# A change to a kernel

A Trainium2 kernel in Tile. Each change is traced through the code before it is run; then its result is given, and at the end why.

## The reference

~~~python
import numpy as np
import jax
import jax.numpy as jnp
def _softmax(x, axis=-1):
    return jax.nn.softmax(x, axis=axis)
def _gelu(x):
    return jax.nn.gelu(x, approximate=True)
def _silu(x):
    return jax.nn.silu(x)
def _sigmoid(x):
    return jax.nn.sigmoid(x)
def _layernorm(x, axis=-1, eps=1e-05):
    m = jnp.mean(x, axis=axis, keepdims=True)
    v = jnp.var(x, axis=axis, keepdims=True)
    return (x - m) / jnp.sqrt(v + eps)
def _scatter_add(tgt, idx, src, axis=0):
    return tgt.at[idx].add(src)
def _segment_sum(src, seg, n):
    return jax.ops.segment_sum(src, seg, n)
kernel_name = 'mk_macaron_d1_jaxref_r4_257eb4'
def setup_inputs(seed: int=0):
    np.random.seed(seed)
    _w = jnp.asarray
    def _L0_attn_setup():
        import jax, jax.numpy as jnp
        import numpy as np
        MASK_VAL = -1000000000.0
        D_MODEL = 256
        N_HEADS = 16
        key = jax.random.key(seed)
        ks = jax.random.split(key, 7)
        b, n, d = (2, 512, D_MODEL)
        def xavier(k, shape):
            fan_in, fan_out = (shape[1], shape[0])
            lim = float(np.sqrt(6.0 / (fan_in + fan_out)))
            return jax.random.uniform(k, shape, jnp.float32, -lim, lim)
        return {'x': jax.random.normal(ks[0], (b, n, d), jnp.float32), 'Wq': xavier(ks[1], (d, d)), 'bq': jnp.zeros((d,), jnp.float32), 'Wkv': xavier(ks[2], (2 * d, d)), 'bkv': jnp.zeros((2 * d,), jnp.float32), 'Wo': xavier(ks[3], (d, d)), 'bo': jnp.zeros((d,), jnp.float32)}
    _L0_attn_in = _L0_attn_setup()
    def _L0_ffn_setup():
        import jax, jax.numpy as jnp
        import numpy as np
        CAPACITY_FACTOR = 1.25
        key = jax.random.key(seed)
        ks = jax.random.split(key, 6)
        B, S, H, E = (4, 1024, 256, 8)
        scale = 1.0 / np.sqrt(H)
        return {'tokens': jax.random.normal(ks[0], (B, S, H), dtype=jnp.float32), 'gate_w': jax.random.normal(ks[1], (E, H), dtype=jnp.float32) * scale, 'w1': jax.random.normal(ks[2], (E, H, H), dtype=jnp.float32) * scale, 'b1': jax.random.normal(ks[3], (E, H), dtype=jnp.float32) * 0.01, 'w2': jax.random.normal(ks[4], (E, H, H), dtype=jnp.float32) * scale, 'b2': jax.random.normal(ks[5], (E, H), dtype=jnp.float32) * 0.01}
    _L0_ffn_in = _L0_ffn_setup()
    _d = {'L0_attn_x': _L0_attn_in['x'], 'L0_attn_Wq': _L0_attn_in['Wq'], 'L0_attn_bq': _L0_attn_in['bq'], 'L0_attn_Wkv': _L0_attn_in['Wkv'], 'L0_attn_bkv': _L0_attn_in['bkv'], 'L0_attn_Wo': _L0_attn_in['Wo'], 'L0_attn_bo': _L0_attn_in['bo'], 'L0_ffn_gate_w': _L0_ffn_in['gate_w'], 'L0_ffn_w1': _L0_ffn_in['w1'], 'L0_ffn_b1': _L0_ffn_in['b1'], 'L0_ffn_w2': _L0_ffn_in['w2'], 'L0_ffn_b2': _L0_ffn_in['b2']}
    _x0 = _d['L0_attn_x']
    _d['L0_attn_x'] = jax.random.normal(jax.random.fold_in(jax.random.key(seed), 1), (8, 1024, 256), dtype=_x0.dtype)
    del _x0
    return _d
def reference(L0_attn_x, L0_attn_Wq, L0_attn_bq, L0_attn_Wkv, L0_attn_bkv, L0_attn_Wo, L0_attn_bo, L0_ffn_gate_w, L0_ffn_w1, L0_ffn_b1, L0_ffn_w2, L0_ffn_b2):
    def _L0_attn_ref(x, Wq, bq, Wkv, bkv, Wo, bo):
        import jax, jax.numpy as jnp
        import numpy as np
        MASK_VAL = -1000000000.0
        D_MODEL = 256
        N_HEADS = 16
        b, n, d = x.shape
        h = N_HEADS
        hd = d // h
        scale = hd ** (-0.5)
        q = x @ Wq.T + bq
        kv = x @ Wkv.T + bkv
        k, v = jnp.split(kv, 2, axis=-1)
        def to_heads(t):
            return t.reshape(b, n, h, hd).transpose(0, 2, 1, 3)
        q, k, v = (to_heads(q), to_heads(k), to_heads(v))
        dots = jnp.einsum('bhid,bhjd->bhij', q * scale, k)
        causal = jnp.triu(jnp.ones((n, n), bool), k=1)
        dots = jnp.where(causal, MASK_VAL, dots)
        attn = jax.nn.softmax(dots, axis=-1)
        out = jnp.einsum('bhij,bhjd->bhid', attn, v)
        out = out.transpose(0, 2, 1, 3).reshape(b, n, d)
        return out @ Wo.T + bo
    def _L0_ffn_ref(tokens, gate_w, w1, b1, w2, b2):
        import jax, jax.numpy as jnp
        import numpy as np
        CAPACITY_FACTOR = 1.25
        B, S, H = tokens.shape
        E = gate_w.shape[0]
        N = B * S
        cap = int(CAPACITY_FACTOR * N / E)
        x = tokens.reshape(N, H)
        probs = jax.nn.softmax(x @ gate_w.T, axis=-1)
        top2_w, top2_idx = jax.lax.top_k(probs, 2)
        a_e = top2_idx.reshape(-1)
        a_w = top2_w.reshape(-1)
        tok_id = jnp.arange(2 * N) // 2
        counts = jnp.bincount(a_e, length=E)
        keep = counts <= cap
        valid = keep[a_e]
        onehot = jax.nn.one_hot(a_e, E, dtype=jnp.int32)
        pos = jnp.take_along_axis(jnp.cumsum(onehot, axis=0) - 1, a_e[:, None], axis=1)[:, 0]
        p = jnp.where(valid, jnp.minimum(pos, cap - 1), cap)
        x_a = x[tok_id]
        buf = jnp.zeros((E, cap + 1, H), dtype=x.dtype).at[a_e, p].set(x_a)
        h = jax.nn.silu(jnp.einsum('ech,efh->ecf', buf, w1) + b1[:, None, :])
        y = jnp.einsum('ecf,egf->ecg', h, w2) + b2[:, None, :]
        contrib = y[a_e, p] * (a_w * valid.astype(x.dtype))[:, None]
        out = contrib.reshape(N, 2, H).sum(axis=1)
        return out.reshape(B, S, H)
    x = L0_attn_x
    x = x + 0.5 * _L0_ffn_ref(_layernorm(x, axis=-1), L0_ffn_gate_w, L0_ffn_w1, L0_ffn_b1, L0_ffn_w2, L0_ffn_b2)
    x = x + _L0_attn_ref(_layernorm(x, axis=-1), L0_attn_Wq, L0_attn_bq, L0_attn_Wkv, L0_attn_bkv, L0_attn_Wo, L0_attn_bo)
    x = x + 0.5 * _L0_ffn_ref(_layernorm(x, axis=-1), L0_ffn_gate_w, L0_ffn_w1, L0_ffn_b1, L0_ffn_w2, L0_ffn_b2)
    return x
_drawn_inputs = setup_inputs
def setup_inputs(seed=0):
    import zlib
    import numpy as np
    out = dict(_drawn_inputs(seed))
    spreads = {'L0_attn_bq': (0.0, 0.8), 'L0_attn_bkv': (0.0, 0.1), 'L0_attn_bo': (0.0, 0.1)}
    factors = {}
    for name, (base, spread) in spreads.items():
        noise = np.random.default_rng([zlib.crc32(name.encode()), seed]).standard_normal(out[name].shape)
        drawn = base * np.exp(spread * noise) if base else spread * noise
        out[name] = jnp.asarray(drawn.astype(out[name].dtype))
    for name, factor in factors.items():
        out[name] = (out[name] * factor).astype(out[name].dtype)
    return out
~~~

## The kernel

This version passes the check below. Parts that the changes do not touch are left out, as marked.

~~~python
from collections import deque
from contextlib import ExitStack
from types import SimpleNamespace
import concourse.bass as bass
import concourse.tile as tile
from concourse import mybir
from concourse.masks import make_causal_mask, make_identity, make_upper_triangular
from concourse._compat import with_exitstack
F32 = mybir.dt.float32
F32R = mybir.dt.float32r
BF16 = mybir.dt.bfloat16
I32 = mybir.dt.int32
AF = mybir.ActivationFunctionType
ALU = mybir.AluOpType
AX = mybir.AxisListType
PSUM = bass.MemoryType.PSUM
DRAM = bass.MemoryType.DRAM
P = 128
EPS = 1e-5
MASK = -1e30
LOWEST = -3e38
# ... lines 22 to 39 left out
):
# ... lines 41 to 54 left out
    on = SimpleNamespace(tensor=nc.tensor, vector=nc.vector, scalar=nc.scalar, gpsimd=nc.gpsimd, sync=nc.sync)
    NOSYNC = mybir.DependencyInfo(mybir.DependencyClass.NoSync, mybir.DependencyReason.DATA)
    const = ctx.enter_context(tc.tile_pool(name="const", bufs=1))
# ... lines 58 to 67 left out
    def ffn_banks(stack, what):
        for tag, bufs in (("wide", 2), ("acc", 2), ("mm", 2)):
            banks[tag] = stack.enter_context(tc.tile_pool(name=f"ps_{tag}_{what}", bufs=bufs, space=PSUM))
# ... lines 71 to 83 left out
    nc.gpsimd.iota(iota_e, pattern=[[1, E]], base=0, channel_multiplier=0, allow_small_or_imprecise_dtypes=True)
    eye = const.tile([P, 2, P], BF16, name="eye")
    above = const.tile([P, 2, P], BF16, name="above")
    for t, op, fill in ((eye, ALU.not_equal, 1.0), (above, ALU.is_ge, MASK)):
        nc.gpsimd.memset(t, 0.0)
        for h in range(2):
            for c in range(2):
                part = t[64 * h : 64 * h + 64, c, :]
                nc.gpsimd.affine_select(
                    out=part, in_=part, pattern=[[-1, P]], compare_op=op, fill=fill, base=64 * c, channel_multiplier=1
                )
    takes = []
    for pr in range(2):
        rows = const.tile([P, 1], F32, name=f"rows{pr}")
        nc.gpsimd.memset(rows, 0.0)
        for k in range(2):
            for h in range(2):
                nc.gpsimd.affine_select(
                    out=rows, in_=rows, pattern=[[0, 1]], compare_op=ALU.not_equal, fill=1.0,
                    base=-(64 * h + 2 * pr + k), channel_multiplier=1,
                )
        take_m = const.tile([P, P], F32R, name=f"take{pr}")
        nc.vector.tensor_copy(take_m, rows.to_broadcast([P, P]))
        takes.append(take_m)
# ... lines 108 to 119 left out
    def weights(pool, bank, transpose, matmul):
# ... lines 121 to 132 left out
        on.vector.tensor_scalar(bqT, bqT, QSCALE, None, ALU.mult)
# ... lines 134 to 208 left out
    def ln_apply(dst, xb, j, mv, r):
        on.vector.tensor_scalar(dst, xb[:, j, :], mv[:, j, 0:1], r, ALU.subtract, ALU.mult)
    def choose(rp, tag, n, lg):
        def new(name, shape=(P, n, E), dt=F32):
            return rp.tile(list(shape), dt, tag=f"{name}{n}", name=f"{name}_{tag}")
        def over_e(a):
            return a.unsqueeze(2).to_broadcast([P, n, E])
        mx = new("mx", (P, n))
        on.vector.tensor_reduce(mx, lg, AX.X, ALU.max)
        lc = new("lc")
        on.vector.tensor_tensor(lc, lg, over_e(mx), ALU.subtract)
        prob = new("prob")
        on.scalar.activation(prob, lc, AF.Exp)
        sm = new("sm", (P, n))
        on.vector.tensor_reduce(sm, prob, AX.X, ALU.add)
        on.vector.reciprocal(sm, sm)
        on.vector.tensor_tensor(prob, prob, over_e(sm), ALU.mult)
        yield
        key = new("key")
        on.vector.tensor_scalar(key, prob, TINY, 1.0, ALU.is_ge, ALU.subtract)
        on.vector.scalar_tensor_tensor(key, key, 1e30, lc, ALU.mult, ALU.min)
        ohs = []
        for k in range(2):
            best = new("best", (P, n))
            on.vector.tensor_reduce(best, key, AX.X, ALU.max)
            cand = new("cand")
            on.vector.tensor_tensor(cand, key, over_e(best), ALU.is_equal)
            on.vector.scalar_tensor_tensor(
                cand, cand, -100.0, iota_e.unsqueeze(1).to_broadcast([P, n, E]), ALU.mult, ALU.add
            )
            first = new("first", (P, n))
            on.vector.tensor_reduce(first, cand, AX.X, ALU.min)
            oh = new(f"oh{k}")
            on.vector.tensor_tensor(oh, cand, over_e(first), ALU.is_equal)
            if k == 0:
                on.vector.scalar_tensor_tensor(key, oh, -1e32, key, ALU.mult, ALU.add)
            ohs.append(oh)
# ... lines 246 to 249 left out
    def run(steps):
        while True:
            try:
                next(steps)
# ... lines 254 to 259 left out
    def any_kept(layer, tally, ps):
# ... lines 261 to 264 left out
        nc.vector.tensor_reduce(counts, ps[:, : TB * E].rearrange("p (t e) -> p e t", e=E), AX.X, ALU.add)
        nc.vector.tensor_scalar(counts, counts, float(CAP), None, ALU.is_le)
        some = route.tile([P, 1], F32, tag=f"some{layer}", name=f"some{layer}")
        nc.vector.tensor_reduce(some, counts, AX.X, ALU.max)
# ... lines 269 to 273 left out
    def routing(layer, logits, wts, slots, idx):
        with tc.tile_pool(name=f"rt{layer}", bufs=1) as rp:
            def new(name, shape=(P, NT, E), dt=F32, bufs=None):
                return rp.tile(list(shape), dt, tag=name, name=f"{name}_{layer}", bufs=bufs)
# ... lines 278 to 282 left out
            def iota(name, n, step=1, channel=0):
                t = new(name, (P, n))
                nc.gpsimd.iota(
                    t, pattern=[[step, n]], base=0, channel_multiplier=channel, allow_small_or_imprecise_dtypes=True
# ... lines 287 to 290 left out
            flat = both.rearrange("p t e -> p (t e)")
            pb = mm(f"pb{layer}")
            nc.tensor.matmul(pb, lhsT=before, rhs=flat, start=True, stop=True)
            pt = mm(f"ptot{layer}")
            nc.tensor.matmul(pt, lhsT=ones, rhs=flat, start=True, stop=True)
# ... lines 296 to 301 left out
            nc.vector.tensor_tensor_scan(
# ... lines 303 to 306 left out
                ALU.mult,
# ... lines 308 to 310 left out
            nc.vector.tensor_tensor(pos, incl, tot, ALU.subtract)
# ... lines 312 to 317 left out
            nc.vector.scalar_tensor_tensor(prob, prob, 0.5, over_t(kept), ALU.mult, ALU.mult)
            for k in range(2):
                pick = new("pick", bufs=2)
                nc.vector.tensor_tensor(pick, ohs[k], slot, ALU.mult)
                pick1 = new("pick1", (P, NT), bufs=2)
                nc.vector.tensor_reduce(pick1, pick, AX.X, ALU.add)
                nc.vector.tensor_copy(slots[k], pick1)
                pick = new("pick", bufs=2)
                nc.vector.tensor_tensor(pick, ohs[k], prob, ALU.mult)
                nc.vector.tensor_reduce(wts[k], pick, AX.X, ALU.add)
# ... lines 328 to 338 left out
            nc.vector.tensor_tensor(
                mt, both.rearrange("p t e -> p e t"), tok.unsqueeze(1).to_broadcast([P, E, NT]), ALU.mult
# ... lines 341 to 344 left out
            for e in range(E):
# ... lines 346 to 352 left out
                nc.gpsimd.tensor_tensor(
                    oh_hi, oh_hi, mt[:, e, :].unsqueeze(2).to_broadcast([P, NT, ST]), ALU.mult
# ... lines 355 to 378 left out
    def experts(layer, w1T, w2T, b1T, xn_d, y_d, idx):
        with tc.tile_pool(name=f"ex{layer}", bufs=2) as ep:
# ... lines 381 to 385 left out
            for e in range(E):
                for s0 in range(0, ST, 4):
                    n = min(4, ST - s0)
                    w = n * P
                    tag = f"{layer}_{e}_{s0}"
                    xgT = ep.tile([P, DC, 512], F32, tag="xgT", name=f"xgT{tag}")
                    for j in range(0, n, 2):
                        pt = mm(f"ptx{tag}_{j}")
                        for i in range(2):
                            s = s0 + j + i
                            xg = ep.tile([P, D], F32, tag="xg", name=f"xg{layer}_{e}_{s}", bufs=8)
# ... lines 397 to 425 left out
                    for j in range(0, n, 2):
                        py = acc(f"py{tag}_{j}")
# ... lines 428 to 446 left out
    def gather_rows(what, t, pool, y_d, slots):
        rows = []
        for k in range(2):
            yg = pool.tile([P, D], F32, tag="yg", name=f"yg{what}_{t}_{k}", bufs=6)
# ... lines 451 to 457 left out
            rows.append(yg)
        return rows
    def add_rows(rows, t, xj, wts):
        for k in range(2):
            nc.vector.scalar_tensor_tensor(xj, rows[k], wts[k][:, t : t + 1], xj, ALU.mult, ALU.add)
    def feed_forward(layer, logits, src, dst):
        stack = ExitStack()
        with stack:
            ffn_banks(stack, f"ffn{layer}")
            wpool = stack.enter_context(tc.tile_pool(name=f"wexp{layer}", bufs=1))
            wts = [wpool.tile([P, NT], F32, name=f"wt{k}_{layer}") for k in range(2)]
            slots = [wpool.tile([P, NT], I32, name=f"slot{k}_{layer}") for k in range(2)]
# ... lines 470 to 480 left out
            for b in range(B):
                xb = x_tile(b, src[b], f"n{layer}")
                st, mv = ln_tiles(f"n{layer}_{b}")
                for j in range(TB):
                    ln_stats(xb, j, st, mv)
                rstd = ln_rstd(mv, f"n{layer}_{b}")[1]
                for j in range(TB):
                    xn = norm.tile([P, D], F32, tag="xn", name=f"xn_n{layer}_{b}_{j}", bufs=4)
# ... lines 489 to 499 left out
    def attention(run_no, src, dst, gate0, logits, tally):
        NU = B * NG
        VW = HD + 1
        FILLS = 3
        stack = ExitStack()
        with stack:
            ps_pair = stack.enter_context(tc.tile_pool(name=f"ps_pair{run_no}", bufs=3, space=PSUM))
            ps_sum = stack.enter_context(tc.tile_pool(name=f"ps_sum{run_no}", bufs=1, space=PSUM))
            ps_bank = stack.enter_context(tc.tile_pool(name=f"ps_bank{run_no}", bufs=1, space=PSUM))
            fixed = stack.enter_context(tc.tile_pool(name=f"fixed{run_no}", bufs=1))
            ap = stack.enter_context(tc.tile_pool(name=f"attn{run_no}", bufs=2))
            ap_route = stack.enter_context(tc.tile_pool(name=f"attn_route{run_no}", bufs=1))
            passing = stack.enter_context(tc.tile_pool(name=f"passing{run_no}", bufs=2, space=DRAM))
# ... lines 513 to 525 left out
            for what in ("tensor", "vector", "scalar", "gpsimd", "sync"):
                setattr(on, what, Lane(getattr(nc, what), what))
            def pair(name):
                return ps_pair.tile([P, 2, 512], F32, tag="pair", name=name)
            spare = [True, 0]
            def bank(name):
                if spare[0]:
                    spare[1] += 1
                    if spare[1] % 2:
                        return ps_sum.tile([P, 512], F32, tag="sum", name=name)
                return ps_bank.tile([P, 512], F32, tag="bank", name=name)
            def matmul(out, lhsT, rhs, start=True, stop=True):
                on.tensor.matmul(out, lhsT=lhsT, rhs=rhs, start=start, stop=stop)
            def transpose(out, in_, n=P):
                on.tensor.transpose(out, in_, ident[:n, :n])
            def product(out, lhsT, rhs, start=True, stop=True):
                for r in range(0, P, 32):
                    matmul(out[r : r + 32], lhsT[:, r : r + 32], rhs, start, stop)
            xbs, xnTs, xns, lns, bases, ons = {}, {}, {}, {}, {}, {}
# ... lines 545 to 550 stand in the diff
                n = TB // 2
                for j in range(0, TB, n):
                    on.sync.dma_start(
                        out=xbs[b][:, j : j + n], in_=src[b, j * P : (j + n) * P].rearrange("(j p) d -> p j d", p=P)
                    )
                    yield 10
            def normed(b, jj):
                mv, ve, rstd = lns[b]
                for j in (2 * jj, 2 * jj + 1):
                    xn = xns[b, j] = norm.tile([P, D], F32, tag="xn", name=f"xn_a{b}_{j}", bufs=4)
                    ln_apply(xn, xbs[b], j, mv, rstd[:, j : j + 1])
                if b:
                    biased(b, jj)
            def biased(b, jj):
                part = xbs[b][:, 2 * jj : 2 * jj + 2, :]
                on.gpsimd.tensor_tensor(part, part, bo_all.unsqueeze(1).to_broadcast([P, 2, D]), ALU.add)
            def biased_late(b):
                for jj in range(TB // 2):
# ... lines 569 to 581 left out
            def enter(b):
                xnT = xnTs[b] = ap.tile([P, DC, S], F32, tag="xnT", name=f"xnT{b}", bufs=1)
                for jj in range(TB // 2):
                    pt = bank(f"pta{b}_{jj}")
                    for i in range(2):
                        xn = xns.pop((b, 2 * jj + i))
# ... lines 588 to 599 left out
            def project(b, gp):
                xnT = xnTs[b]
                parts = parts_d[b, gp] = passing.tile([2, 8, 4, HD, S], F32, tag=f"parts{gp}", name=f"parts{b}_{gp}")
                for s0 in range(0, S, 512):
                    for t, (wT, bT, scale) in enumerate(((wqT, bqT, QSCALE), (wkT, bkT, 1.0))):
                        pq = bank(f"pq{b}_{gp}_{s0}_{t}")
                        for o in (0, 256):
                            for c in range(DC):
                                product(
                                    pq[:, o : o + 256],
                                    wT[:, c, gp * P : (gp + 1) * P],
# ... lines 611 to 616 left out
                        whole = ap.tile([P, 512], F32, tag="whole", name=f"whole{b}_{gp}_{s0}_{t}")
                        high = ap.tile([P, 512], F32R, tag="high", name=f"high{b}_{gp}_{s0}_{t}", bufs=3)
                        low = ap.tile([P, 512], F32R, tag="low", name=f"low{b}_{gp}_{s0}_{t}", bufs=3)
                        on.scalar.activation(whole, pq, AF.Identity, bias=bT[:, gp : gp + 1], scale=scale)
                        on.scalar.copy(high, whole)
                        on.gpsimd.tensor_tensor(low.bitcast(F32), whole, high.bitcast(F32), ALU.subtract)
                        for c in range(4):
                            part = (high, low)[c // 2 if t else c % 2]
                            on.sync.dma_start(out=parts[t, :, c, :, s0 : s0 + 512], in_=part.bitcast(F32))
                        yield
            def fetch(u, s0=0, w=S, lag=8):
                b, g = divmod(u, NG)
                gp, k = divmod(g, 2)
                for pr in range(2):
                    for t in range(2):
                        h = 4 * k + 2 * pr
                        on.sync.dma_start(
                            out=qks[u % 3][:, t, pr, s0 : s0 + w].bitcast(F32),
                            in_=parts_d[b, gp][t, h : h + 2].rearrange("h c d s -> (h c d) s")[:, s0 : s0 + w],
                        )
                        yield lag
            def values_of(b):
                xb, xnT = xbs[b], xnTs[b]
                lg = (
                    gate0[0][:, b * TB : (b + 1) * TB, :]
                    if gate0 is not None
                    else ap_route.tile([P, TB, E], F32, tag="lg", name=f"lg{b}")
                )
                for j in range(TB):
                    pv = bank(f"pv{b}_{j}")
# ... lines 647 to 661 left out
                    yield
                mv, ve, rstd = lns.pop(b)
                base = bases[b] = ap_route.tile([P, TB, E], F32, tag="base", name=f"base{b}", bufs=3)
                scaled = ap_route.tile([P, TB, E], F32, tag="scaled", name=f"scaled{b}")
                def over_e(a):
                    return a.unsqueeze(2).to_broadcast([P, TB, E])
                def over_t(a):
                    return a.unsqueeze(1).to_broadcast([P, TB, E])
                std = norm.tile([P, TB], F32, tag="std", name=f"std{b}")
                on.gpsimd.tensor_tensor(std, ve, rstd, ALU.mult)
                on.gpsimd.tensor_tensor(base, over_e(mv[:, :, 0]), over_t(gate_sum), ALU.mult)
                on.gpsimd.tensor_tensor(scaled, lg, over_e(std), ALU.mult)
                on.gpsimd.tensor_tensor(base, base, scaled, ALU.add)
                on.gpsimd.tensor_tensor(base, base, over_t(gate_off), ALU.add)
            def gate_first(b):
                if gate0 is not None:
                    lg = gate0[0][:, b * TB : (b + 1) * TB, :]
                    both = (yield from choose(ap_route, f"f{b}", TB, lg))[2]
# ... lines 680 to 729 stand in the diff
                    for h in range(2):
                        on.sync.dma_start(
                            out=negs[u % 2][hf][64 * h : 64 * h + 4].bitcast(F32), in_=rows[4 * h : 4 * h + 4]
                        )
                return steps, settle
            owed = deque()
            count = [0]
            def e_steps(u):
# ... lines 738 to 784 stand in the diff
                    for h in range(4):
                        r = 32 * h
                        v0 = (4 * g + h) * VW
# ... lines 788 to 798 stand in the diff
                        on.scalar.copy(att, pav.pop(hf))
                        if u + 1 == NU:
                            last_rows(b, hf, att)
                            return
                        on.sync.dma_start(
                            out=sums_d[b].rearrange("h r s -> (h r) s")[g * P : (g + 1) * P, hf * 512 : hf * 512 + 512],
                            in_=att,
# ... lines 806 to 815 stand in the diff
                    ons[b] = ap.tile([P, DC, S], F32, tag="on", name=f"on{b}", bufs=1)
                s = slice(512 * hf, 512 * hf + 512)
                m = n * HD
                heads = sums_d[b][8 * gp : 8 * gp + n, :, s]
                row = ons[b][:m, gp, s]
                few = ap.tile([P, 32], F32, tag="few", name=f"few{b}_{gp}_{hf}")
                on.sync.dma_start(out=few[:m], in_=heads[:, HD, :].rearrange("h (k s) -> h k s", s=32))
                on.sync.dma_start(out=row, in_=heads[:, :HD])
                yield lags[0]
                on.vector.reciprocal(few[:m], few[:m])
                yield lags[1]
                inv = passing.tile([8, 512], F32, tag="inv", name=f"inv{b}_{gp}_{hf}")
                on.sync.dma_start(out=inv[:n].rearrange("h (k s) -> h k s", s=32), in_=few[:m])
                yield lags[2]
                rs = ap.tile([P, 512], F32, tag="rs", name=f"rs{b}_{gp}_{hf}")
                on.sync.dma_start(out=rs[:m], in_=inv[:n].unsqueeze(1).to_broadcast([n, HD, 512]))
                yield lags[3]
                on.gpsimd.tensor_tensor(row, row, rs[:m], ALU.mult)
                yield 1
            def last_rows(b, hf, att):
                work.append(turned_rows(b, hf, att))
                work.append(leave(b, range(4 * hf, 4 * hf + 4)))
            def turned_rows(b, hf, att):
                po = bank(f"po{hf}")
                for j in range(4):
                    transpose(po[:, j * P : (j + 1) * P], att[:, j * P : (j + 1) * P])
                rs = ap.tile([P, 4, 4], F32, tag="last_rs", name=f"last_rs{hf}")
                heads = po.rearrange("p (j h r) -> p j h r", h=4, r=32)
                on.vector.reciprocal(rs, heads[:, :, :, HD])
                rows = last_on[0]
                on.vector.tensor_tensor(
                    rows[:, :, P // 2 :].rearrange("p j (h r) -> p j h r", r=HD),
                    heads[:, :, :, :HD],
                    rs.unsqueeze(3).to_broadcast([P, 4, 4, HD]),
                    ALU.mult,
                )
# ... lines 852 to 858 left out
            def leave(b, tiles=range(TB)):
# ... lines 860 to 864 left out
                for j in tiles:
                    px = bank(f"px{b}_{j}")
# ... lines 867 to 883 left out
                    if j + 1 == TB:
# ... lines 885 to 887 left out
                        xbs.pop(b)
                        bases.pop(b)
                        ons.pop(b)
                    yield
            def regate(b):
                st, mv = gate_lns.pop(b)
# ... lines 894 to 897 left out
                on.gpsimd.tensor_tensor(
# ... lines 899 to 901 left out
                    ALU.mult,
                )
                on.gpsimd.tensor_tensor(lg, lg, mean, ALU.subtract)
                on.gpsimd.tensor_tensor(lg, lg, rstd.unsqueeze(2).to_broadcast([P, TB, E]), ALU.mult)
# ... lines 906 to 909 left out
            def drain(work):
                for _ in work:
                    pass
            def take(works):
                while works:
                    try:
                        next(works[0])
                        return
                    except StopIteration:
                        works.popleft()
            drain(read(0))
            turning = weights(ap, bank, transpose, matmul) if gate0 is not None else iter(())
            next(turning, None)
            next(turning, None)
            drain(prepare(0))
            entering = enter(0)
            next(entering)
            next(entering)
            projecting = project(0, 0)
            for _ in range(8):
                next(projecting)
            drain(fetch(0, 0, 512))
            drain(entering)
            drain(projecting)
            drain(fetch(0, 512, 512))
            for pair_of in negs:
                for t in pair_of:
# ... lines 937 to 942 stand in the diff
            side = deque([iter([None] * 12), biased_late(0), prepare(1)])
            timed = []
            behind = [0.0]
            last_on = []
            def gap(rate):
                n = 0
                most = 2 if len(owed) > 2 else 1
                while owed and n < most and owed[0][0] <= count[0]:
                    owed.popleft()[1]()
                    n += 1
                behind[0] += rate
                while behind[0] >= 1:
# ... lines 955 to 961 stand in the diff
                        lag = next(entry[1], None)
# ... lines 963 to 980 stand in the diff
                            work.append(leave(b - 1))
                        work += [project(b + 1, 1), values_of(b + 1)]
                    if b:
                        start(divide(b - 1, 1, 0), 4)
                        start(divide(b - 1, 1, 1), 8)
                    side.append(gate_first(b))
                elif g == 1 and b + 1 == B:
                    work.append(leave(b - 1))
                elif g == 2:
                    if b + 2 < B:
                        start(read(b + 2), 30)
                    if b + 1 == B:
                        start(divide(b, 0, 0), 12)
                        start(divide(b, 0, 1), 16)
                        start(divide(b, 1, 0, 4, (8, 1, 6, 8)), 30)
                elif g == 3:
                    if b:
                        side.append(regate(b - 1))
                    if b + 1 < B:
                        start(divide(b, 0, 0), 8)
                        start(divide(b, 0, 1), 20)
                    if b + 2 < B:
                        side.append(prepare(b + 2))
                    if b + 1 == B:
# ... lines 1005 to 1011 stand in the diff
                    start(fetch(2, lag=5), 26)
                elif u >= 0 and u + 2 < NU:
                    start(fetch(u + 2), 8)
                ms, settle = m_steps(u + 1) if u + 1 < NU else (None, None)
# ... lines 1016 to 1023 stand in the diff
                            continue
                        due()
                        steps[k]()
# ... lines 1027 to 1034 stand in the diff
                    while side:
                        drain(side.popleft())
            while owed:
                owed.popleft()[1]()
            for entry in timed:
                drain(entry[1])
            spare[0] = True
            while work:
                drain(work.popleft())
            drain(regate(B - 1))
            for what in ("tensor", "vector", "scalar", "gpsimd", "sync"):
                setattr(on, what, getattr(nc, what))
    logits = [route.tile([P, NT, E], F32, name=f"logits{k}") for k in range(2)]
    tallies = [tally_tile("0"), tally_tile("1")]
    attention(0, x, out, (logits[0], tallies[0]), logits[1], tallies[1])
    def kept_at_all(layer, tally):
        with ExitStack() as stack:
            ffn_banks(stack, f"count{layer}")
            return any_kept(layer, tally, acc(f"cnt{layer}"))
# ... lines 1054 to 1078 left out
def kernel(**inputs):
# ... lines 1080 to 1086 left out
    for name in _INS:
        a = _np.ascontiguousarray(inputs[name])
        arrays[f"in_{name}_dram"] = a
        args.append(
            nc.dram_tensor(f"in_{name}_dram", a.shape, _mybir.dt.from_np(a.dtype), kind="ExternalInput").ap()
        )
    shape = arrays["in_L0_attn_x_dram"].shape
    args.append(nc.dram_tensor("out_0_dram", shape, F32, kind="ExternalOutput").ap())
# ... lines 1095 to 1098 left out
~~~

## The check

Each version is built for the chip and then run in the instruction-level simulator with its race detector on. The run must end, and the outputs must be finite and agree with the reference within bounds. A version can fail by a data race, a semaphore race, a deadlock, NaN or inf, wrong values, a read of memory that it has not written, or a refusal by the build. The simulator fills memory that was never written with NaN and refuses most reads of bytes that still belong to an earlier tile. Tile gives a tile its slot at its first write; tiles of one tag take their slots in the order in which the code first writes them, while other ready work may be reordered; a deadlock over slots is found when the kernel is built.

## Change 1, to the kernel above

~~~diff
--- before.py
+++ after.py
@@ -545,6 +545,9 @@
             sums_d, parts_d, invs = {}, {}, {}
             qks = [fixed.tile([P, 2, 2, S], F32R, name=f"qk{run_no}_{k}") for k in range(3)]
             negs = [[fixed.tile([P, 512], F32R, name=f"neg{run_no}_{k}_{hf}") for hf in range(2)] for k in range(2)]
+            mx_tiles = [
+                [fixed.tile([P, 2, 2, 4, 4], F32, name=f"mx{run_no}_{k}_{hf}") for hf in range(2)] for k in range(3)
+            ]
             vaugs = [fixed.tile([P, TB, NH * VW + 32 - VW], F32, name=f"vaug{run_no}_{k}") for k in range(2)]
             def read(b):
                 xbs[b] = xpool.tile([P, TB, D], F32, tag="x", name=f"x_a{run_no}_{b}")
@@ -680,50 +683,69 @@
                     on.vector.tensor_tensor(gate0[1], gate0[1], both, ALU.add)
             def m_steps(u):
                 q, k = qks[u % 3][:, 0], qks[u % 3][:, 1]
-                mxs = {}
-                def fill(ib, j0, pr):
-                    hf, i = divmod(ib, 4)
-                    w = min(512, (ib + 1) * P - j0)
-                    last_part = j0 + w == (ib + 1) * P
-                    sm = pair(f"sm{u}_{ib}_{j0}_{pr}")
-                    for h in range(2):
-                        r = 64 * h
-                        matmul(
-                            sm[:, h, :w],
-                            q[r : r + 64, pr, ib * P : (ib + 1) * P],
-                            k[r : r + 64, pr, j0 : j0 + w],
-                            start=True,
-                            stop=not last_part,
-                        )
-                    if last_part:
-                        for c in range(2):
-                            for h in range(2):
-                                r = 64 * h
-                                matmul(
-                                    sm[:, h, w - P : w],
-                                    eye[r : r + 64, c, :],
-                                    above[r : r + 64, c, :],
-                                    start=False,
-                                    stop=(c == 1),
-                                )
-                    if hf not in mxs:
-                        mxs[hf] = ap.tile([P, 2, 2, 2, 4], F32, tag="mx", name=f"mx{u}_{hf}", bufs=3)
-                    on.vector.tensor_reduce(mxs[hf][:, j0 // 512, :, pr, i], sm[:, :, :w], AX.X, ALU.max)
-                todo = [(ib, 0) for ib in (3, 2, 1, 0)]
-                todo += [(ib, 0) for ib in (4, 5, 6, 7)] + [(ib, 512) for ib in (7, 6, 5, 4)]
-                steps = [lambda ib=ib, j0=j0, pr=pr: fill(ib, j0, pr) for ib, j0 in todo for pr in range(2)]
+                def fill(hf, pieces):
+                    sm = pair("sm{}_{}_{}_{}".format(u, *pieces[0][:3]))
+                    for ib, j0, pr, at in pieces:
+                        w = min(512, (ib + 1) * P - j0)
+                        last_part = j0 + w == (ib + 1) * P
+                        for h in range(2):
+                            r = 64 * h
+                            matmul(
+                                sm[:, h, at : at + w],
+                                q[r : r + 64, pr, ib * P : (ib + 1) * P],
+                                k[r : r + 64, pr, j0 : j0 + w],
+                                start=True,
+                                stop=not last_part,
+                            )
+                        if last_part:
+                            for c in range(2):
+                                for h in range(2):
+                                    r = 64 * h
+                                    matmul(
+                                        sm[:, h, at + w - P : at + w],
+                                        eye[r : r + 64, c, :],
+                                        above[r : r + 64, c, :],
+                                        start=False,
+                                        stop=(c == 1),
+                                    )
+                    mx = mx_tiles[u % 3][hf]
+                    ib, j0, pr, at = pieces[0]
+                    own = j0 == 512 * hf
+                    if len(pieces) == 1:
+                        g = (0, 2, 1, 3)[ib % 4]
+                        out, in_ = mx[:, :, pr, g, (0 if own else (0, 1, 3, 1)[ib % 4])], sm
+                    elif pieces[1][2] == pr:
+                        flat = mx[:, :, pr].rearrange("p h g s -> p h (g s)")
+                        out, in_ = flat[:, :, 3:7], sm.rearrange("p h (n w) -> p h n w", w=P)
+                    else:
+                        out, in_ = mx[:, :, :, 2, 0], sm.rearrange("p h (n w) -> p h n w", w=2 * P)
+                    on.vector.tensor_reduce(out, in_, AX.X, ALU.max)
+                todo = []
+                for hf in range(2):
+                    i = 4 * hf
+                    todo += [(hf, [(ib, 0, pr, 0)]) for ib in range(i, i + 4) if hf for pr in range(2)]
+                    j0 = 512 * hf
+                    todo += [(hf, [(i + 3, j0, pr, 0)]) for pr in range(2)]
+                    todo += [(hf, [(i, j0, pr, 0), (i + 2, j0, pr, P)]) for pr in range(2)]
+                    todo += [(hf, [(i + 1, j0, 0, 0), (i + 1, j0, 1, 2 * P)])]
+                steps = [lambda a=a: fill(*a) for a in todo]
                 def settle(hf):
-                    mx = mxs[hf]
-                    if hf:
-                        on.vector.tensor_tensor(mx[:, 0], mx[:, 0], mx[:, 1], ALU.max)
-                    neg = ap.tile([P, 2, 2, 2, 4], F32R, tag="mneg", name=f"mneg{u}_{hf}")
-                    high, low = neg[:, :, :, 0, :], neg[:, :, :, 1, :]
-                    on.vector.tensor_scalar(high, mx[:, 0], -1.0, None, ALU.mult)
+                    mx = ap.tile([P, 4, 2, 2], F32, tag="mxr", name=f"mxr{u}_{hf}")
+                    on.vector.tensor_reduce(
+                        mx.rearrange("p x b a -> p x a b"),
+                        mx_tiles[u % 3][hf].rearrange("p h r (a b) s -> p (h r) a b s", a=2),
+                        AX.X,
+                        ALU.max,
+                    )
+                    mx = mx.rearrange("p x b a -> p x (b a)")
+                    neg = ap.tile([P, 4, 2, 4], F32R, tag="mneg", name=f"mneg{u}_{hf}")
+                    high, low = neg[:, :, 0], neg[:, :, 1]
+                    on.vector.tensor_scalar(high, mx, -1.0, None, ALU.mult)
                     on.vector.scalar_tensor_tensor(
-                        low.bitcast(F32), mx[:, 0], -1.0, high.bitcast(F32), ALU.mult, ALU.subtract
+                        low.bitcast(F32), mx, -1.0, high.bitcast(F32), ALU.mult, ALU.subtract
                     )
                     side = ap.tile([P, 32], F32, tag="mside", name=f"mside{u}_{hf}")
-                    on.vector.transpose(side, neg.bitcast(F32).rearrange("p a b c d -> p (a b c d)"))
+                    on.vector.transpose(side, neg.bitcast(F32).rearrange("p x c i -> p (x c i)"))
                     rows = passing.tile([8, 512], F32, tag="rows", name=f"rows{u}_{hf}")
                     on.sync.dma_start(out=rows.rearrange("c (i s q) -> s c i q", i=4, s=4), in_=side)
                     yield 6
@@ -738,47 +760,63 @@
                 b, g = divmod(u, NG)
                 q, k = qks[u % 3][:, 0], qks[u % 3][:, 1]
                 pav = {}
-                def fill(hf, jb, pr, pTs):
-                    off = max(0, jb - 4 * hf) * P
-                    w = 512 - off
-                    sc = pair(f"sc{u}_{hf}_{jb}_{pr}")
-                    q0 = hf * 512 + off
-                    for h in range(2):
-                        r = 64 * h
-                        matmul(
-                            sc[:, h, :w],
-                            k[r : r + 64, pr, jb * P : (jb + 1) * P],
-                            q[r : r + 64, pr, q0 : q0 + w],
-                            start=True,
-                            stop=False,
-                        )
-                    for h in range(2):
-                        r = 64 * h
-                        matmul(
-                            sc[:, h, :w],
-                            takes[pr][r : r + 64, :],
-                            negs[u % 2][hf][r : r + 64, off:],
-                            start=False,
-                            stop=True,
-                        )
-                    pT = pTs[pr] = ap.tile([P, 2, 512], F32, tag="pT", name=f"pT{u}_{hf}_{jb}_{pr}", bufs=6)
-                    on.scalar.activation(pT[:, :, :w], sc[:, :, :w], AF.Exp)
-                    if jb >= 4 * hf:
+                def fill(hf, pieces, pTs):
+                    sc = pair("sc{}_{}_{}_{}".format(u, hf, *pieces[0][:2]))
+                    i = 4 * hf
+                    for jb, pr, at in pieces:
+                        off = max(0, jb - i) * P
+                        w = 512 - off
+                        q0 = hf * 512 + off
+                        for h in range(2):
+                            r = 64 * h
+                            matmul(
+                                sc[:, h, at : at + w],
+                                k[r : r + 64, pr, jb * P : (jb + 1) * P],
+                                q[r : r + 64, pr, q0 : q0 + w],
+                                start=True,
+                                stop=False,
+                            )
+                        for h in range(2):
+                            r = 64 * h
+                            matmul(
+                                sc[:, h, at : at + w],
+                                takes[pr][r : r + 64, :],
+                                negs[u % 2][hf][r : r + 64, off:],
+                                start=False,
+                                stop=True,
+                            )
+                    pT = ap.tile([P, 2, 512], F32, tag="pT", name="pT{}_{}_{}_{}".format(u, hf, *pieces[0][:2]), bufs=6)
+                    on.scalar.activation(pT, sc, AF.Exp)
+                    jb, pr, _ = pieces[0]
+                    if jb >= i:
+                        if len(pieces) == 1:
+                            part, n = pT[:, :, :P], [[0, 2], [1, P]]
+                        elif pieces[1][1] == pr:
+                            part, n = pT[:, :, : 2 * P].rearrange("p h (n w) -> p h n w", w=P), [[0, 2], [0, 2], [1, P]]
+                        else:
+                            part = pT.rearrange("p h (n w) -> p h n w", w=2 * P)[:, :, :, :P]
+                            n = [[0, 2], [0, 2], [1, P]]
                         on.gpsimd.affine_select(
-                            out=pT[:, :, :P],
-                            in_=pT[:, :, :P],
-                            pattern=[[0, 2], [1, P]],
+                            out=part,
+                            in_=part,
+                            pattern=n,
                             compare_op=ALU.is_ge,
                             fill=0.0,
                             base=0,
                             channel_multiplier=-1,
                         )
-                    if pr == 1:
+                    for jb, pr, at in pieces:
+                        got = pTs.setdefault(jb, {})
+                        got[pr] = (pT, at)
+                        if len(got) < 2:
+                            continue
+                        w = 512 - max(0, jb - i) * P
                         cuts = [(0, w)] if w <= 256 or jb == 0 else [(0, w // 2), (w // 2, w)]
                         for n, cut in enumerate(cuts):
-                            end = n + 1 == len(cuts)
-                            owed.append((count[0] + (5 if jb >= 4 * hf else 3), lambda cut=cut, end=end: values(hf, jb, pTs, cut, end)))
-                def values(hf, jb, pTs, cut, whole):
+                            end = jb == i + 2 and n + 1 == len(cuts)
+                            ready = count[0] + (5 if jb >= i else 3)
+                            owed.append((ready, lambda jb=jb, got=got, cut=cut, end=end: values(hf, jb, got, cut, end)))
+                def values(hf, jb, got, cut, end):
                     if hf not in pav:
                         pav[hf] = ps_sum.tile([P, 512], F32, tag="sum", name=f"pav{u}_{hf}")
                     off = max(0, jb - 4 * hf) * P
@@ -788,11 +826,11 @@
                         matmul(
                             pav[hf][r : r + 32, off + cut[0] : off + cut[1]],
                             vaugs[b % 2][:, jb, v0 : v0 + 32],
-                            pTs[h // 2][:, h % 2, cut[0] : cut[1]],
+                            got[h // 2][0][:, h % 2, got[h // 2][1] + cut[0] : got[h // 2][1] + cut[1]],
                             start=(jb == 0),
-                            stop=(jb == 4 * hf + 3),
-                        )
-                    if jb == 4 * hf + 3 and whole:
+                            stop=(jb == 4 * hf + 2),
+                        )
+                    if end:
                         if g == 0 and hf == 0:
                             sums_d[b] = passing.tile([NH, 32, S], F32, tag="sums", name=f"sums{b}")
                         att = ap.tile([P, 512], F32, tag="att", name=f"att{u}_{hf}")
@@ -806,10 +844,11 @@
                         )
                 steps = []
                 for hf in range(2):
-                    for jb in range(4 * hf + 4):
-                        pTs = {}
-                        for pr in range(2):
-                            steps.append(lambda hf=hf, jb=jb, pr=pr, pTs=pTs: fill(hf, jb, pr, pTs))
+                    i, pTs = 4 * hf, {}
+                    todo = [[(jb, pr, 0)] for jb in range(i + 1) for pr in range(2)]
+                    todo += [[(i + 3, pr, 0), (i + 1, pr, P)] for pr in range(2)]
+                    todo += [[(i + 2, 0, 0), (i + 2, 1, 2 * P)]]
+                    steps += [lambda hf=hf, a=a, pTs=pTs: fill(hf, a, pTs) for a in todo]
                 return steps
             def divide(b, gp, hf, n=8, lags=(14, 2, 8, 16)):
                 if b not in ons:
@@ -937,6 +976,9 @@
                     on.gpsimd.memset(t.bitcast(F32), 0.0)
             for t in vaugs:
                 on.gpsimd.memset(t, 1.0)
+            for pair_of in mx_tiles:
+                for t in pair_of:
+                    on.gpsimd.memset(t, -3.0e38)
             drain(fetch(1))
             drain(read(1))
             work = deque([turning, values_of(0)])
@@ -955,7 +997,7 @@
                     take(work)
                     behind[0] -= 1
             def start(steps, lag=0):
-                timed.append([count[0] + lag, steps])
+                timed.append([count[0] + (3 * lag + 2) // 4, steps])
             def due():
                 for entry in list(timed):
                     while entry[0] <= count[0]:
@@ -963,18 +1005,18 @@
                         if lag is None:
                             timed.remove(entry)
                             break
-                        entry[0] = count[0] + lag
+                        entry[0] = count[0] + (3 * lag + 2) // 4
             settle = None
             for u in range(-1, NU):
                 b, g = divmod(u, NG)
-                rate, every = 17 / 16, FILLS
+                rate, every = 17 / 12, FILLS
                 if u < 0:
-                    rate, every = 23 / 12, 2
+                    rate, every = 23 / 9, 2
                 elif g == 0:
                     spare[0] = False
                     if b == 0:
                         work.append(project(0, 1))
-                        rate = 2
+                        rate = 8 / 3
                     if b + 1 < B:
                         work += [enter(b + 1), project(b + 1, 0)]
                         if b:
@@ -1005,7 +1047,7 @@
                         start(divide(b, 1, 1, 4, (6, 1, 4, 5)), 4)
                         last_on.append(ap.tile([P, 4, P], F32, tag="wsb", name="last_on", bufs=4))
                         on.gpsimd.memset(last_on[0], 0.0)
-                        rate = 2
+                        rate = 8 / 3
                 if settle is not None:
                     start(settle(1))
                 if u == 0:
@@ -1016,8 +1058,8 @@
                 es = e_steps(u) if u >= 0 else None
                 if u + 1 == NU:
                     every = 2
-                for k in range(24):
-                    if k == 8 and settle is not None:
+                for k in range(18):
+                    if k == 5 and settle is not None:
                         start(settle(0))
                     for steps in (es, ms):
                         if steps is None:
@@ -1027,8 +1069,7 @@
                         count[0] += 1
                         if count[0] % every == 0:
                             gap(rate)
-                    if k % 2 or u < 0 or g in (0, 3):
-                        take(side)
+                    take(side)
                 if g == NG - 1:
                     while work and u + 1 < NU:
                         drain(work.popleft())
~~~

### Trace

1. The hunks, in order.
   - `mx_tiles`: six fixed SBUF tiles [P,2,2,4,4] F32, 256 B per partition each.
   - `m_steps`: several score pieces now share one `pair` tile, and the maxima go to `mx_tiles[u % 3][hf]`. `settle` reduces them into the new tag `mxr`.
   - `e_steps.fill`: shared `sc`/`pT` tiles. `values` takes `got`, and the last block becomes `jb == i + 2`.
   - Step lists: 18 steps instead of 24.
   - New memsets of `mx_tiles`.
   - `start`/`due` scale lags by `(3 * lag + 2) // 4`. Rates are rescaled, the loop runs `range(18)`, `settle(0)` starts at k == 5, and `take(side)` runs every trip.

2. Do the m pieces fill the tile exactly? For hf=0: ib 3 has w=512. Pieces (0, w=128 at 0) and (2, w=384 at 128) sum to 512. ib 1 twice has 256+256. For hf=1, ib 4..7 with j0=0 give 512 each, and the rest repeats the hf=0 pattern. The counts are 5 and 13, so 18, matching `range(18)`. hf 0 ends after k=4, so `settle(0)` at k == 5 follows its five fills.

3. Can the second piece's `start=True` spoil the first? By the Trainium skill's PSUM page, `first_mm` clears the written bits of the bank and quadrants, not the data. The first piece has already received both masking matmuls, and PSUM writes land in issue order on TensorE. Bank h receives only row tile h (`r = 64 * h`), so no two row tiles share a bank. Closed.

4. Do the maxima reach the right slot? g = (0,2,1,3) maps ib 0,2,1,3 to g 0,1,2,3. `flat[:, :, 3:7]` is (g0,s3) and (g1,s0..s2): block 0 is ib i and blocks 1-3 are ib i+2. The foreign parts use (g0,s0), (g2,s1), (g1,s3), (g3,s1), with no overlap. Unused slots hold -3e38 from the memset, emitted before the first reduce. In `settle`, g = 2a+b is written at 2b+a, which gives ib order 0,1,2,3. `neg` keeps its byte layout (x = 2h+pr, c, i), so the transpose is unchanged. The reduce's input has four free dims. Closed by the indices.

5. The e pieces: (i+3: 128 at 0, i+1: 384 at 128) and (i+2: 256 at 0, 256 at 256). `activation(pT, sc, AF.Exp)` therefore reads only written columns. The affine_select blocks are 0:128 and 128:256, or 0:128 and 256:384, each the diagonal of its piece. `values` reads `at + cut`. jb=0 starts all 512 columns of each quadrant. The FIFO order ends ..., i+3, i+1, i+2, so `end` falls on the last item.

6. Can `pT` with 6 buffers stall? With both streams, fill f runs at relative count 2f and gaps come at 3, 6, ..., 36. Items become ready as follows: f1: 7; f3: 11 three times; f4: 13; f6: 15; f8: 19 twice; f10: 23 twice; f12: 27 twice; f14: 33 twice; f16: 37 three times; f17: 39. Popping by `most` leaves exactly [37,37,37,39] to carry into the next u. f2's tile is finished at gap 15, before f8 at count 16. In the last u (one stream, a gap every 2), f8 is emitted before gap 10 finishes f2's tile, yet only sc8 and sc9 precede it, within three `pair` slots. No cycle.

7. Are `negs` written before their readers? `settle(1)` starts at c0 and its `yield 6` becomes 5. In a normal u, hf 1 starts at count 10. In the last u it starts at f5, count 5, and `due()` stands before `steps[k]()`, so the DMAs are emitted just in time. `settle(0)` runs in the preceding u.

8. Fetches: lag 8 becomes 6, so the four DMAs are at 6, 12, 18, 24 of 36. `fetch(2, lag=5), 26` becomes 20, 24, 28, 32. By count 20 six gaps at 8/3 give about 16 takes of `project(0, 1)`, as the eight gaps at 2 did before. The yields inside `project` are partly left out. Work left over is drained at each g == NG-1 but the last.

9. `divide` reads `heads = sums_d[b][8 * gp : 8 * gp + n, :, s]`. The writer is the `att` DMA emitted inside the `end` item, so emission order decides which bytes are read. Does each divide follow its writer?
   - g == 0: `divide(b - 1, 1, 1), 8` becomes 6. The carried items [1,1,1,3] are popped two at gap 3 and two at gap 6. `due()` at count 6 comes after gap 6, so the order holds.
   - g == 2, last b: 9, 12, 23. Their writers end by the previous u's gap 15, gap 6, and this u's gap 15.
   - g == 3, earlier b: 6 and 15, for g0/g1 rows finished long before.

10. Another is `start(divide(b, 1, 1, 4, (6, 1, 4, 5)), 4)` in the last u. The lag is (12+2)//4 = 3. It reads heads 8..11, columns 512:1024, of `sums_d[7]`, which g=2, hf=1 writes. That `end` item was queued by f17 of the previous u at count 34 with ready 39, relative 3 in the last u. Here `every = 2` and c0 = 18 + 36·31 is even, so gaps fall at 2, 4, ... Gap 2 pops two of the carried items, leaving [1,3,...]. At k=3, count is 3 and `due()` runs first, so the divide emits both reads. Only then does f3 run, and gap 4 pops the last two items and emits the `att` DMA.

11. Was the old order different? The old lag of 4 put the read at count 4. The old final item was queued at 46 with ready 51, relative 3, and was popped at gap 4, before `due()` at count 4. The rounding from 4 to 3 loses that margin.

12. What do the early reads find? Dependencies follow emission, so the later write merely waits for the read and no race arises. `sums_d[7]` is a DRAM tile of tag `sums`, and the guess is that b=7 takes the bytes of b=5. That quarter of heads 8..11 has not been written under the new tile and still holds b=5's bytes. The address is the same on every schedule.

13. Weighing: score packing, maxima and slot pressure all close. Step 10 is certain by counting: an attention sum is fetched before it is written, likely from bytes that still belong to an earlier tile. Since the simulator refuses most such reads, the forecast is a refused stale read. Were DRAM not covered, the stale finite sums would give wrong values in batch 7 instead.

Verdict before the run: it reads memory that it has not written, or goes out of bounds (chance of passing: 5 in 100).

### Result

The version produced NaN or inf.

~~~text
NonfiniteError: sums7_17063 has 2048 nan elements, 100%
~~~

## Trying a fix

Step 10 found it. `sums7` is the tile its early `divide` reads, and 2048 elements are the `few` read: n = 4 heads by 512 columns of row `HD`, all NaN. The read must follow gap 4; only this call's rounded lag of 3 misses its writer.

~~~diff
--- before.py
+++ after.py
@@ -1045,5 +1045,5 @@
                         side.append(prepare(b + 2))
                     if b + 1 == B:
-                        start(divide(b, 1, 1, 4, (6, 1, 4, 5)), 4)
+                        start(divide(b, 1, 1, 4, (6, 1, 4, 5)), 5)
                         last_on.append(ap.tile([P, 4, P], F32, tag="wsb", name="last_on", bufs=4))
                         on.gpsimd.memset(last_on[0], 0.0)
~~~

Lag 5 scales to (15 + 2) // 4 = 4. Gap 4 runs before `due()` at count 4 and pops the last carried item, so the `att` DMA is emitted first. Later stages fall at 9, 10, 13 and 17, inside the 18 fills and before the final `leave`. The other divides keep their writers ahead, one exactly at gap 6. What remains is a fault in left-out lines or a numeric slip hidden behind this NaN; both look unlikely. Chance of passing: 90 in 100.

The patched version passed the check.

The run confirms that the read at count 4, behind gap 4, finds written sums; the patched version was not run on a chip. The patch cures the fault and gives up one count of earlier start in this call. The word "rounded" in "rounded lag of 3" is wrong: three quarters of 4 is exactly 3. The order still rests on counts, as does `start(divide(b - 1, 1, 1), 8)`, due exactly at gap 6. The pass fits the forecast, but tests no hunk alone.

## Why change 1 failed

Tile derives dependencies from the order in which accesses are emitted (the deciding rule, from the way Tile builds), so nothing sends a read after a write that comes later. Before the change, the pop at gap 4 ran ahead of `due()` at count 4, and that alone protected these lines.

A chip would also be harmed (not run): the program reads those sums before they exist, so it would divide whatever the memory held.

The trace in hindsight. Step 10 decided the case, and its counts hold (c0 = 18 + 36·31 is even, read at 3, write at gap 4).

Step 12, "still holds b=5's bytes", is false of what the simulator read: every element was NaN. Step 13, "a refused stale read", is false: the run ended in NonfiniteError, not a refusal. Its fallback, "the stale finite sums", did not come about either.

Step 11 is right that the fall from 4 to 3 loses the margin; only its word "rounding" is wrong. The margin went because the fixed `5` in `ready` and the gaps at every 2 were not scaled with the lag.

Step 8 rests partly on left-out yields in `project`, which the printed lines do not settle. The patched version passed with that part unchanged.

To carry over. When a change rescales the counters by which a kernel's generators emit work, recount for each timed reader whether the queued item that emits its writer still runs first, above all in the last unit, where the gap period differs.
